# A change to a kernel

A Trainium2 kernel in raw Bass. Each change is traced through the code before it is run; then its result is given, and at the end why.

## The inputs

The reference program's inputs, by name, type and shape:

~~~text
x: float32 [4, 256, 256]
ctx_512: float32 [4, 256, 64]
mask_SxS2_bk1: bool [256, 256]
mask_BxS2_bf0: bool [4, 256]
g_xattn: float32 [2]
g_ffn: float32 [2]
L0_xattn_Wq: float32 [64, 64]
L0_xattn_Wk: float32 [64, 64]
L0_xattn_gamma_raw: float32 []
L0_ffn_gate_up_proj: float32 [4, 256, 512]
L0_ffn_down_proj: float32 [4, 256, 256]
L1_xattn_Wq: float32 [64, 64]
L1_xattn_bq: float32 [64]
L1_xattn_Wk: float32 [64, 64]
L1_xattn_bk: float32 [64]
L1_ffn_gate_w: float32 [256, 64]
L1_ffn_w_gate: float32 [64, 256, 96]
L1_ffn_w_up: float32 [64, 256, 96]
L1_ffn_w_down: float32 [64, 96, 256]
~~~

## The kernel

This version passes the check below. Parts that the changes do not touch are left out, as marked.

~~~python
from contextlib import ExitStack
import concourse.bass as bass
from concourse import mybir
F32 = mybir.dt.float32
U8 = mybir.dt.uint8
BF16 = mybir.dt.bfloat16
F16 = mybir.dt.float16
I32 = mybir.dt.int32
U32 = mybir.dt.uint32
ALU = mybir.AluOpType
ACT = mybir.ActivationFunctionType
P = 128
# ... lines 13 to 29 left out
def gated_layers_kernel(nc, x, ctx_in, mask_ss, mask_bs, g_xattn, g_ffn, wq0, wk0, gamma_raw, gate_up, down,
                        wq1, bq1, wk1, bk1, router_w, w_gate_up, w_down, out):
    B, S, D = x.shape
    C = ctx_in.shape[2]
    NT = B * S // P
    HB = S // P
    NE0, _, GU = gate_up.shape
    I0 = GU // 2
    KC = D // P
    IC = I0 // P
# ... lines 40 to 46 stand in the diff
    SCORE_SCALE = float(C) ** -0.5
    x_f = x.rearrange("b s d -> (b s) d").rearrange("(t p) d -> p t d", p=P)
    out_f = out.rearrange("b s d -> (b s) d").rearrange("(t p) d -> p t d", p=P)
    ctx_f = ctx_in.rearrange("b s d -> (b s) d").rearrange("(t p) d -> p t d", p=P)
    ROW = D + NE
# ... lines 52 to 57 left out
    with ExitStack() as stack:
        def sb(name, shape, dt=F32):
            return stack.enter_context(nc.sbuf_tensor(name, shape, dt))
        def sem(name):
            return stack.enter_context(nc.semaphore(name))
        ident = sb("ident", [P, P])
        xs = sb("xs", [P, NT, D])
# ... lines 65 to 75 left out
        scores = sb("scores", [P, NT, S])
# ... lines 77 to 93 left out
        a_scale = sb("a_scale", [P, NT])
        a_shift = sb("a_shift", [P, NT])
        base = sb("base", [P, NT, D])
        xn = sb("xn", [P, NT, D])
        xn_t = sb("xn_t", [P, KC, T])
        gu_w = sb("gu_w", [P, NE0, KC, GU])
        down_w = sb("down_w", [P, NE0, IC, D])
        silu0 = sb("silu0", [P, 2, IC * TE])
        up0 = sb("up0", [P, 2, IC * TE])
        h0_t = sb("h0_t", [P, 2, IC, TE])
        y0_t = sb("y0_t", [P, KC, T])
# ... lines 105 to 110 left out
        router = sb("router", [P, KC, NE])
        logits = sb("logits", [P, NT, NE])
# ... lines 113 to 121 left out
        before = sb("before", [P, P], BF16)
# ... lines 123 to 126 left out
        first_row = sb("first_row", [P, NE])
# ... lines 128 to 130 left out
        x_rows = sb("x_rows", [P, NT, ROW])
# ... lines 132 to 164 left out
        diag = xn_t[:].rearrange("p k t -> p (k t)").rearrange("p (n k j) -> p n k j", n=2, k=TOP_K_EXPERTS)
        picks = [t[:].rearrange("p t s -> p (t s)") for t in (sim, work, adj, base)]
        psum = stack.enter_context(nc.psum_tensor("psum", [P, N_BANKS, BANK], F32))
# ... lines 168 to 174 stand in the diff
        pen_step, pen_ready = sem("pen_step"), sem("pen_ready")
        sig_ready, adj_ready = sem("sig_ready"), sem("adj_ready")
        base_ready = sem("base_ready")
        var_ready, rstd_ready, shift_ready = sem("var_ready"), sem("rstd_ready"), sem("shift_ready")
        top8_ready, rest_ready = sem("top8_ready"), sem("rest_ready")
        ab_ready = sem("ab_ready")
        xn_ready = sem("xn_ready")
        h0_ready = sem("h0_ready")
        ebias_ready, exp_ready, dead_ready = sem("ebias_ready"), sem("exp_ready"), sem("dead_ready")
        l_neg_ready, e_ready, rw_ready = sem("l_neg_ready"), sem("e_ready"), sem("rw_ready")
        consts_ready, rows_ready, rows_cleared = sem("consts_ready"), sem("rows_ready"), sem("rows_cleared")
        x3_ready, x_rows_ready = sem("x3_ready"), sem("x_rows_ready")
# ... lines 187 to 189 left out
        w_landed = [sem(f"w_landed{n}") for n in range(W_RING)]
        scattered = [sem(f"scattered{n}") for n in range(Y_RING)]
        xt_filled, xt_copied, gu_filled = sem("xt_filled"), sem("xt_copied"), sem("gu_filled")
        silu1_ready, h_ready, y_filled, y_ready = sem("silu1_ready"), sem("h_ready"), sem("y_filled"), sem("y_ready")
        over_x, over_target_ready = sem("over_x"), sem("over_target_ready")
        over_begun = sem("over_begun")
        picks_landed = [sem(f"picks_landed{n}") for n in range(K_RING)]
        diag_ready, picks_summed = sem("diag_ready"), sem("picks_summed")
        out_ready, stored = sem("out_ready"), sem("stored")
        fills = []
        def add_fill(name, engine):
# ... lines 201 to 206 stand in the diff
        F_SIM[0], F_SIM[1] = add_fill("sim", "dve"), add_fill("sim", "act")
        F_CTX[1] = add_fill("ctx", "act")
        F_PROJ[0, 1], F_PROJ[1, 1] = add_fill("q0", "act"), add_fill("k0", "act")
        F_SIM[2], F_SIM[3] = add_fill("sim", "act"), add_fill("sim", "act")
# ... lines 211 to 255 stand in the diff
            who = fills[i][1]
            n = sum(1 for f in fills[:i + 1] if f[1] == who)
# ... lines 258 to 264 stand in the diff
            return range(0, NT) if b is None else range(b * HB, (b + 1) * HB)
        def span(b):
# ... lines 267 to 273 stand in the diff
            return src.rearrange("p (g e) -> p e g", e=NE0) if permuted else src
        def need(eng, semaphore, n):
            if not (isinstance(n, int) and n <= 0):
                eng.wait_ge(semaphore, n)
# ... lines 278 to 285 left out
        def _(sp):
# ... lines 287 to 329 left out
            with sp.Fori(0, total_over) as j:
                first = sp.value_load(over_first[0:1, bass.ds(j, 1)], min_val=0, max_val=NE * T)
# ... lines 332 to 354 left out
        def _(pool):
# ... lines 356 to 374 left out
            pool.tensor_scalar(pen_s[:], mask_s8[:], MASKED, None, ALU.mult).then_inc(pen_step, 1)
            pool.wait_ge(ld["mb"], 16)
            pool.tensor_scalar(pen_b[:], mask_b8[:], MASKED, None, ALU.mult).then_inc(pen_step, 1)
            pool.wait_ge(pen_step, 3)
            for b in range(B):
                for h in range(HB):
                    pool.tensor_tensor(pen[:, b * HB + h], pen_s[:, h], pen_b[:, b], ALU.add).then_inc(pen_ready, 1)
            def inverse_deviation(n, b):
                tiles, count = span(b), layernorm_count(n, b)
                pool.wait_ge(var_ready, count)
# ... lines 385 to 396 stand in the diff
            pool.wait_ge(coef_ready, 1)
            pool.wait_ge(shift_ready, 1)
# ... lines 399 to 413 stand in the diff
                    t = b * HB + h
                    if n == 0:
                        pool.wait_ge(rows_cleared, 16)
                        pool.wait_ge(place_ready, b + 1)
                        pool.wait_ge(x_rows_ready, HB * (b + 1))
                    pool.indirect_dma_start(rows_dram, bass.IndirectOffsetOnAxis(ap=place_at[:, t, k:k + 1], axis=0),
# ... lines 420 to 435 stand in the diff
                pool.wait_ge(y_ready, e + 1)
                for i in range(SUBS):
                    pool.indirect_dma_start(picks_dram, bass.IndirectOffsetOnAxis(ap=target[0:SLOTS, e % T_RING, i:i + 1], axis=0),
# ... lines 439 to 441 left out
            with pool.Fori(0, total_over) as j:
                pool.wait_ge(y_ready, j + (UNITS + 1))
                pool.wait_ge(over_target_ready, j + 1)
                pool.sem_inc(over_begun, 1)
# ... lines 446 to 449 left out
        def _(pe):
            def begin(i):
                if i >= N_BANKS:
                    emptied(pe, i - N_BANKS)
# ... lines 454 to 463 left out
            def query_times_key(layer, fill, b):
                begin(fill[b])
                for h in range(HB):
                    t = b * HB + h
                    last = pe.matmul(bank(fill[b])[:, h * S:(h + 1) * S], proj_t[:, 2 * layer, t * P:(t + 1) * P],
                                     proj_t[:, 2 * layer + 1, b * S:(b + 1) * S], start=True, stop=True)
                last.then_inc(bank_filled, 1)
# ... lines 471 to 488 left out
            for w in (2, 3):
                for half in range(2):
                    project(w, half)
# ... lines 492 to 499 stand in the diff
                pe.wait_ge(adj_ready, HB * (b + 1))
                for h in range(HB):
                    for m in range(HB):
                        last = pe.transpose(bank(i)[:, h * S + m * P:h * S + (m + 1) * P],
                                            adj[:, b * HB + m, h * P:(h + 1) * P], ident[:])
                last.then_inc(bank_filled, 1)
            def transpose_normed(fill, rows, ready, b):
                i = fill[b]
                begin(i)
                pe.wait_ge(ready, HB * (b + 1))
                for k in range(KC):
                    for h in range(HB):
                        last = pe.transpose(bank(i)[:, k * S + h * P:k * S + (h + 1) * P],
# ... lines 513 to 538 stand in the diff
                    for k in range(KC):
                        t = b * HB + h
                        last = pe.transpose(bank(i)[:, h * D + k * P:h * D + (k + 1) * P],
                                            y0_t[:, k, t * P:(t + 1) * P], ident[:])
                last.then_inc(bank_filled, 1)
            def router_logits(b):
                i = F_LOGIT[b]
                emptied(pe, F_XNT2[b])
                begin(i)
                for h in range(HB):
                    t = b * HB + h
                    for k in range(KC):
# ... lines 551 to 588 stand in the diff
                pe.wait_ge(chosen_ready, b + 1)
                for h in range(HB):
                    t = b * HB + h
                    at = bank(i)[:, h * NE:(h + 1) * NE]
                    for n in range(t):
# ... lines 594 to 608 stand in the diff
            for t in range(NT):
                last = pe.matmul(bank(F_COUNT)[:, 0:NE], ones_b[:], chosen[:, t, :], start=t == 0, stop=t == NT - 1)
            last.then_inc(bank_filled, 1)
            begin(F_OVER)
            pe.wait_ge(over_diag_ready, 1)
            pe.matmul(bank(F_OVER)[:, 0:3 * P], ones_f[:], over_diag[:].rearrange("p n j -> p (n j)"), start=True, stop=True).then_inc(bank_filled, 1)
# ... lines 615 to 688 left out
        def _(act):
            def filled(i):
                act.wait_ge(bank_filled, i + 1)
            def copy_ctx(half):
                filled(F_CTX[half])
                act.copy(ctx_t[:, half * HALF:(half + 1) * HALF], bank(F_CTX[half])[0:C, :]).then_inc(evac["act"], 1)
            def copy_projection(w, half):
                i = F_PROJ[w, half]
                filled(i)
                dst = proj_t[:, w, half * HALF:(half + 1) * HALF]
                if w < 2:
                    act.copy(dst, bank(i)[0:C, :]).then_inc(evac["act"], 1)
                else:
# ... lines 702 to 708 stand in the diff
            copy_ctx(1)
            copy_projection(0, 1)
            copy_projection(1, 1)
            copy_scaled(sim, F_SIM, 2, SIM_SCALE)
            copy_scaled(sim, F_SIM, 3, SIM_SCALE)
# ... lines 714 to 731 stand in the diff
                    dst, ready = (x_rows[:, t, 0:D], x_rows_ready) if n == 3 else (xn[:, t], xn_ready)
                    act.activation(dst, xs[:, t], ACT.Identity, bias=shift[:, n, t:t + 1], scale=rstd[:, n, t:t + 1]).then_inc(ready, 1)
            def evacuate_xnt(fill, permuted, b):
# ... lines 735 to 755 stand in the diff
                    act.activation(work[:, t], work[:, t], ACT.Exp, bias=exp_bias[:, t:t + 1], scale=rstd[:, 2, t:t + 1],
# ... lines 757 to 763 stand in the diff
                    act.activation(e_val[:, t], logits[:, t], ACT.Exp, bias=l_neg[:, t:t + 1]).then_inc(e_ready, 1)
            def finish_x3(b):
# ... lines 766 to 816 stand in the diff
            total_over = load_over(act)
            def silu_gate(e):
                act.wait_ge(gu_filled, e + 1)
                need(act, h_ready, e - 1)
                act.activation(silu1[:, e % 2], psum[0:I1, 2 + e % 2, 0:CAP], ACT.Silu).then_inc(silu1_ready, 1)
            def copy_y(e):
# ... lines 823 to 825 left out
                act.copy(y_slots[0:SLOTS, n].rearrange("p i d -> p (i d)"), psum[0:SLOTS, 4 + e % 2, 0:SUBS * D]).then_inc(y_ready, 1)
# ... lines 827 to 839 left out
        def _(dve):
# ... lines 841 to 845 left out
            def filled(i):
                dve.wait_ge(bank_filled, i + 1)
            def statistics(n, b):
                tiles, both = tiles_of(b), span(b)
                for t in tiles:
                    last = dve.bn_stats(stats[:, t], xs[:, t])
                link(last)
                for t in tiles:
                    last = dve.bn_aggr(mv[:, n, t], stats[:, t])
                link(last)
                dve.tensor_scalar(neg_mean[:, n, both], mv[:, n, both, 0], -1.0, None, ALU.mult)
                dve.tensor_scalar(var_eps[:, n, both], mv[:, n, both, 1], EPS, None, ALU.add).then_inc(var_ready, 1)
            filled(F_W)
            dve.tensor_copy(w_t[:].rearrange("p w c -> p (w c)"), bank(F_W)[0:C, 0:4 * C]).then_inc(evac["dve"], 1)
            filled(F_PROJ[1, 0])
            dve.tensor_copy(proj_t[:, 1, 0:HALF], bank(F_PROJ[1, 0])[0:C, :]).then_inc(evac["dve"], 1)
# ... lines 862 to 871 stand in the diff
                        dve.max(top8[:, t, r], (work if r else sim)[:, t]).then_inc(top8_ready, 1)
                    if r < ROUNDS - 1:
# ... lines 874 to 886 stand in the diff
            link(dve.tensor_tensor(coef[:, 0:1], tg[:, 0:1], gam[:], ALU.mult))
            link(dve.tensor_scalar(coef[:, 1:2], coef[:, 0:1], 0.5, None, ALU.mult))
            dve.tensor_tensor(coef[:, 2:3], tg[:, 0:1], coef[:, 0:1], ALU.subtract).then_inc(coef_ready, 1)
            def mix_adjacencies(b):
# ... lines 891 to 897 stand in the diff
                                              op0=ALU.mult, op1=ALU.add))
            def add_layer0(b):
# ... lines 900 to 909 stand in the diff
                                                    op0=ALU.subtract, op1=ALU.mult)
                link(last)
# ... lines 912 to 915 left out
                for t in tiles:
                    dve.scalar_tensor_tensor(out=exp_bias[:, t:t + 1], in0=row_max[:, t:t + 1], scalar=-1.0,
                                             in1=rstd[:, 2, t:t + 1], op0=ALU.mult, op1=ALU.mult).then_inc(ebias_ready, 1)
            def add_softmax(b):
# ... lines 920 to 932 left out
            def choose_experts(b):
                tiles, both = tiles_of(b), span(b)
                emptied(dve, F_LOGIT[b])
                for t in tiles:
                    last = dve.max(l_top[:, t], logits[:, t])
                link(last)
                dve.tensor_scalar(l_neg[:, both], l_top[:, both, 0], -1.0, None, ALU.mult).then_inc(l_neg_ready, 1)
                for t in tiles:
                    last = dve.match_replace(logits_left[:, t], l_top[:, t], logits[:, t], REMOVED)
                link(last)
                dve.tensor_scalar(chosen[:, both], logits_left[:, both], REMOVED / 2, None, ALU.is_lt).then_inc(chosen_ready, 1)
            def place_rows(b):
# ... lines 945 to 949 left out
                link(last)
                for t in tiles:
# ... lines 952 to 958 stand in the diff
                    last = dve.max(place8[:, t], place[:, t])
                link(last)
                dve.tensor_scalar(place_at[:, both], place8[:, both], -1.0, None, ALU.add).then_inc(place_ready, 1)
            def router_weights(b):
                tiles, both = tiles_of(b), span(b)
                dve.wait_ge(e_ready, tiles.stop)
                dve.wait_ge(chosen_ready, b + 1)
                for t in tiles:
                    last = dve.scalar_tensor_tensor(out=e_val[:, t], in0=chosen[:, t], scalar=1.0, in1=e_val[:, t], op0=ALU.mult,
                                                    op1=ALU.mult, accum_out=e_sum[:, t:t + 1])
                link(last)
                link(dve.reciprocal(e_scale[:, both], e_sum[:, both]))
                link(dve.tensor_scalar(e_scale[:, both], e_scale[:, both], tg[:, 3:4], None, ALU.mult))
                dve.tensor_tensor(rw[:, both], e_val[:, both], e_scale[:, both].rearrange("p (t a) -> p t a", a=1).to_broadcast([P, HB, NE]),
                                  ALU.mult).then_inc(rw_ready, 1)
            def pick_weights(b):
                dve.wait_ge(rw_ready, b + 1)
                for t in tiles_of(b):
                    for k in range(TOP_K_EXPERTS):
# ... lines 978 to 1020 stand in the diff
            dve.tensor_scalar(n_over[:], bank(F_COUNT)[:, 0:NE], 1.0, -1.0, ALU.max, ALU.add).then_inc(evac["dve"], 1)
            emptied(dve, F_COUNT)
# ... lines 1023 to 1125 left out
~~~

## The check

Each version is built for the chip and then run in the instruction-level simulator with its race detector on. The run must end, and the outputs must be finite and agree with the reference within bounds. A version can fail by a data race, a semaphore race, a deadlock, NaN or inf, wrong values, a read of memory that it has not written, or a refusal by the build. The simulator fills memory that was never written with NaN and refuses most reads of bytes that still belong to an earlier tile.

## Change 1, to the kernel above

~~~diff
--- before.py
+++ after.py
@@ -40,7 +40,7 @@
     T = B * S
     NE, I1, _ = w_down.shape
     HALF = T // 2
-    TE = HALF // NE0
+    TE = S // NE0
     TOPK = max(1, int(S * TOP_K_RATIO))
     ROUNDS = -(-TOPK // 8)
     SIM_SCALE = 1.0 / (float(C // HEADS0) ** 0.5 * HEADS0)
@@ -168,7 +168,8 @@
         ld = {n: sem("ld_" + n) for n in ("x", "ctx", "w", "bias", "gates", "ms", "mb", "gu", "down", "router")}
         ident_zero, ident_ready = sem("ident_zero"), sem("ident_ready")
         bank_filled = sem("bank_filled")
-        evac = {who: sem(who + "_evac") for who in ("act", "dve")}
+        evac = {who: sem(who + "_evac") for who in ("act", "dve", "score", "adjt", "xnt", "yt", "xnt2", "logit", "rank", "gu", "gu_dve", "down")}
+        down_step, silu0_ready = sem("down_step"), sem("silu0_ready")
         tanh_ready = sem("tanh_ready")
         coef_ready = sem("coef_ready")
         dve_step = sem("dve_step")
@@ -201,6 +202,13 @@
             fills.append((name, engine))
             return len(fills) - 1
         F_CTX, F_PROJ, F_SIM, F_SCORE = {}, {}, {}, {}
+        F_ADJT, F_XNT, F_YT, F_XNT2, F_LOGIT, F_RANK = {}, {}, {}, {}, {}, {}
+        F_GU, F_DOWN = {}, {}
+        def add_fills(*names):
+            homes = {"score": F_SCORE, "adjt": F_ADJT, "xnt": F_XNT, "yt": F_YT, "xnt2": F_XNT2, "logit": F_LOGIT, "rank": F_RANK,
+                     "gu": F_GU, "gu_dve": F_GU, "down": F_DOWN}
+            for name, n in names:
+                homes[name][n] = add_fill(name, name)
         F_CTX[0] = add_fill("ctx", "act")
         F_W = add_fill("w", "dve")
         F_PROJ[0, 0], F_PROJ[1, 0] = add_fill("q0", "act"), add_fill("k0", "dve")
@@ -211,45 +219,15 @@
         for w in (2, 3):
             for half in range(2):
                 F_PROJ[w, half] = add_fill("proj", "act")
-        for b in range(B):
-            F_SCORE[b] = add_fill("score", "act")
-        F_ADJT, F_XNT, F_YT, F_XNT2, F_LOGIT = {}, {}, {}, {}, {}
-        F_GATE, F_UP, F_DOWN = {}, {}, {}
-        def add_gate_up_fills(q):
-            F_GATE[q], F_UP[q] = add_fill("gate", "act"), add_fill("up", "act")
-        def add_down_fill(q):
-            F_DOWN[q] = add_fill("down", "act")
-        for fill, name, who in ((F_ADJT, "adjt", "dve"), (F_XNT, "xnt", "act")):
-            for b in (0, 1):
-                fill[b] = add_fill(name, who)
-        for q in range(NE0):
-            if q == NE0 - 1:
-                F_ADJT[2] = add_fill("adjt", "dve")
-            add_gate_up_fills(q)
-            if q:
-                add_down_fill(q - 1)
-        add_down_fill(NE0 - 1)
-        F_XNT[2] = add_fill("xnt", "act")
-        F_ADJT[3] = add_fill("adjt", "dve")
-        F_YT[0], F_YT[1] = add_fill("yt", "dve"), add_fill("yt", "dve")
-        F_XNT[3] = add_fill("xnt", "act")
-        add_gate_up_fills(NE0)
-        for q in range(NE0 + 1, 2 * NE0 - 1):
-            add_gate_up_fills(q)
-            add_down_fill(q - 1)
-        F_XNT2[0], F_XNT2[1] = add_fill("xnt2", "act"), add_fill("xnt2", "act")
-        add_gate_up_fills(2 * NE0 - 1)
-        F_LOGIT[0], F_LOGIT[1] = add_fill("logit", "act"), add_fill("logit", "act")
-        add_down_fill(2 * NE0 - 2)
-        add_down_fill(2 * NE0 - 1)
-        F_RANK = {}
-        F_RANK[0], F_RANK[1] = add_fill("rank", "dve"), add_fill("rank", "dve")
-        F_YT[2], F_YT[3] = add_fill("yt", "dve"), add_fill("yt", "dve")
-        F_XNT2[2], F_LOGIT[2] = add_fill("xnt2", "act"), add_fill("logit", "act")
-        F_XNT2[3] = add_fill("xnt2", "act")
-        F_RANK[2] = add_fill("rank", "dve")
-        F_LOGIT[3] = add_fill("logit", "act")
-        F_RANK[3] = add_fill("rank", "dve")
+        add_fills(("adjt", 0), ("score", 0), ("score", 1), ("xnt", 0), ("score", 2),
+                  ("gu", 0), ("gu", 1), ("gu", 2), ("adjt", 1), ("gu", 3), ("down", 0),
+                  ("score", 3), ("yt", 0), ("xnt", 1),
+                  ("gu", 4), ("gu", 5), ("gu", 6), ("gu", 7), ("down", 1),
+                  ("xnt2", 0), ("logit", 0), ("yt", 1), ("adjt", 2), ("rank", 0), ("xnt", 2),
+                  ("gu_dve", 8), ("gu_dve", 9), ("gu_dve", 10), ("gu_dve", 11), ("down", 2),
+                  ("xnt2", 1), ("logit", 1), ("yt", 2), ("rank", 1), ("adjt", 3), ("xnt", 3),
+                  ("gu_dve", 12), ("gu_dve", 13), ("xnt2", 2), ("gu_dve", 14), ("logit", 2), ("gu_dve", 15), ("rank", 2), ("down", 3),
+                  ("yt", 3), ("xnt2", 3), ("logit", 3), ("rank", 3))
         F_COUNT = add_fill("count", "dve")
         F_OVER = add_fill("over", "dve")
         def emptied(eng, i):
@@ -258,7 +236,7 @@
             eng.wait_ge(evac[who], n)
         def bank(i):
             return psum[:, i % N_BANKS, :]
-        LAYERNORMS = ((0, None), (1, 0), (1, 1), (1, 2), (1, 3), (2, 0), (2, 1), (3, 0), (3, 1), (2, 2), (2, 3), (3, 2), (3, 3))
+        LAYERNORMS = ((0, None), (1, 0), (1, 1), (2, 0), (3, 0), (1, 2), (2, 1), (3, 1), (1, 3), (2, 2), (3, 2), (2, 3), (3, 3))
         def layernorm_count(n, b):
             return LAYERNORMS.index((n, b)) + 1
         def tiles_of(b):
@@ -267,7 +245,7 @@
             return slice(tiles_of(b).start, tiles_of(b).stop)
         def xn_t_view(k, b, permuted):
             if permuted:
-                return xn_t[:, k].rearrange("p (f e b g) -> p f e b g", f=2, e=NE0, b=B // 2)[:, b // 2, :, b % 2, :]
+                return xn_t[:, k, b * S:(b + 1) * S].rearrange("p (e g) -> p e g", e=NE0)
             return xn_t[:, k, b * S:(b + 1) * S]
         def xn_bank_view(i, k, permuted):
             src = bank(i)[:, k * S:(k + 1) * S]
@@ -385,12 +363,10 @@
                 pool.tensor_tensor(rstd[:, n, tiles], var_eps[:, n, tiles], minus_half[:, tiles], ALU.pow).then_inc(rstd_ready, 1)
                 pool.wait_ge(rstd_ready, count)
                 pool.tensor_tensor(shift[:, n, tiles], neg_mean[:, n, tiles], rstd[:, n, tiles], ALU.mult).then_inc(shift_ready, 1)
-            def up_times_silu(half, experts):
-                for e in experts:
-                    q = half * NE0 + e
-                    emptied(pool, F_UP[q])
-                    if q >= 2:
-                        pool.wait_ge(bank_filled, F_DOWN[q - 2] + 1)
+            def up_times_silu(*which):
+                for q in which:
+                    emptied(pool, F_GU[q])
+                    need(pool, down_step, q - 1)
                     pool.tensor_tensor(h0_t[:, q % 2].rearrange("p i t -> p (i t)"), silu0[:, q % 2], up0[:, q % 2],
                                        ALU.mult).then_inc(h0_ready, 1)
             inverse_deviation(0, None)
@@ -399,15 +375,12 @@
             pool.tensor_scalar(a_scale[:], rstd[:, 0], coef[:, 2:3], 1.0, ALU.mult, ALU.add).then_inc(ab_ready, 1)
             pool.tensor_scalar(a_shift[:], shift[:, 0], coef[:, 2:3], None, ALU.mult).then_inc(ab_ready, 1)
             inverse_deviation(1, 0)
+            up_times_silu(0, 1, 2, 3)
             inverse_deviation(1, 1)
-            up_times_silu(0, range(NE0))
-            for n, b in ((1, 2), (1, 3), (2, 0), (2, 1)):
-                inverse_deviation(n, b)
-            up_times_silu(1, (0,))
+            inverse_deviation(2, 0)
+            up_times_silu(4, 5, 6, 7)
             inverse_deviation(3, 0)
-            up_times_silu(1, (1,))
-            inverse_deviation(3, 1)
-            up_times_silu(1, (2, 3))
+            inverse_deviation(1, 2)
             def place_rows(b, picked_from, picked_to):
                 for n in range(picked_from, picked_to):
                     h, k = n // TOP_K_EXPERTS, n % TOP_K_EXPERTS
@@ -420,16 +393,23 @@
                                             x_rows[:, t, :], None).then_inc(placed[b], 16)
             PICKS = HB * TOP_K_EXPERTS
             place_rows(0, 0, 2)
+            inverse_deviation(2, 1)
+            place_rows(0, 2, 9)
+            inverse_deviation(3, 1)
+            place_rows(0, 9, PICKS)
+            place_rows(1, 0, 3)
+            inverse_deviation(1, 3)
+            place_rows(1, 3, 5)
             inverse_deviation(2, 2)
-            place_rows(0, 2, 4)
+            place_rows(1, 5, 10)
+            inverse_deviation(3, 2)
+            place_rows(1, 10, PICKS)
+            place_rows(2, 0, 3)
             inverse_deviation(2, 3)
-            place_rows(0, 4, 10)
-            inverse_deviation(3, 2)
-            place_rows(0, 10, 13)
+            place_rows(2, 3, 9)
             inverse_deviation(3, 3)
-            place_rows(0, 13, PICKS)
-            for b in range(1, B):
-                place_rows(b, 0, PICKS)
+            place_rows(2, 9, PICKS)
+            place_rows(3, 0, PICKS)
             total_over = load_over(pool)
             def scatter(e):
                 n = e % Y_RING
@@ -492,8 +472,6 @@
             for w in (2, 3):
                 for half in range(2):
                     emptied(pe, F_PROJ[w, half])
-            for b in range(B):
-                query_times_key(1, F_SCORE, b)
             def transpose_adj(b):
                 i = F_ADJT[b]
                 begin(i)
@@ -513,26 +491,31 @@
                                             rows[:, b * HB + h, k * P:(k + 1) * P], ident[:])
                 last.then_inc(bank_filled, 1)
             def expert_down0(q):
-                i = F_DOWN[q]
-                begin(i)
+                b, e = q // NE0, q % NE0
+                i = F_DOWN[b]
+                if e == 0:
+                    begin(i)
                 pe.wait_ge(h0_ready, q + 1)
                 for hc in range(KC):
                     for ic in range(IC):
-                        last = pe.matmul(bank(i)[:, hc * TE:(hc + 1) * TE], down_w[:, q % NE0, ic, hc * P:(hc + 1) * P],
+                        c = (e * KC + hc) * TE
+                        last = pe.matmul(bank(i)[:, c:c + TE], down_w[:, e, ic, hc * P:(hc + 1) * P],
                                          h0_t[:, q % 2, ic, :], start=ic == 0, stop=ic == IC - 1)
-                last.then_inc(bank_filled, 1)
+                last.then_inc(down_step, 1)
+                if e == NE0 - 1:
+                    pe.sem_inc(bank_filled, 1)
             def expert_gate_up0(q):
-                half, e = q // NE0, q % NE0
-                for part, fill in enumerate((F_GATE[q], F_UP[q])):
-                    begin(fill)
+                b, e = q // NE0, q % NE0
+                begin(F_GU[q])
+                for part in range(2):
                     for ic in range(IC):
                         for k in range(KC):
-                            c = part * I0 + ic * P
-                            last = pe.matmul(bank(fill)[:, ic * TE:(ic + 1) * TE], gu_w[:, e, k, c:c + P],
-                                             xn_t[:, k, half * HALF + e * TE:half * HALF + (e + 1) * TE], start=k == 0, stop=k == KC - 1)
-                    last.then_inc(bank_filled, 1)
+                            c, at = part * I0 + ic * P, (part * IC + ic) * TE
+                            last = pe.matmul(bank(F_GU[q])[:, at:at + TE], gu_w[:, e, k, c:c + P],
+                                             xn_t[:, k, b * S + e * TE:b * S + (e + 1) * TE], start=k == 0, stop=k == KC - 1)
+                last.then_inc(bank_filled, 1)
             def transpose_y0(b):
-                emptied(pe, F_DOWN[b // 2 * NE0 + NE0 - 1])
+                emptied(pe, F_DOWN[b])
                 i = F_YT[b]
                 begin(i)
                 for h in range(HB):
@@ -551,38 +534,6 @@
                         last = pe.matmul(bank(i)[:, h * NE:(h + 1) * NE], xn_t[:, k, t * P:(t + 1) * P], router[:, k, :],
                                          start=k == 0, stop=k == KC - 1)
                 last.then_inc(bank_filled, 1)
-            transpose_adj(0)
-            transpose_adj(1)
-            transpose_normed(F_XNT, xn, xn_ready, 0)
-            transpose_normed(F_XNT, xn, xn_ready, 1)
-            pe.wait_ge(ld["gu"], 16 * NE0)
-            pe.wait_ge(ld["down"], 16 * NE0)
-            emptied(pe, F_XNT[1])
-            for q in range(NE0):
-                if q == NE0 - 1:
-                    transpose_adj(2)
-                expert_gate_up0(q)
-                if q:
-                    expert_down0(q - 1)
-            expert_down0(NE0 - 1)
-            transpose_normed(F_XNT, xn, xn_ready, 2)
-            transpose_adj(3)
-            transpose_y0(0)
-            transpose_y0(1)
-            transpose_normed(F_XNT, xn, xn_ready, 3)
-            emptied(pe, F_XNT[3])
-            expert_gate_up0(NE0)
-            for q in range(NE0 + 1, 2 * NE0 - 1):
-                expert_gate_up0(q)
-                expert_down0(q - 1)
-            transpose_normed(F_XNT2, x_rows, x_rows_ready, 0)
-            transpose_normed(F_XNT2, x_rows, x_rows_ready, 1)
-            expert_gate_up0(2 * NE0 - 1)
-            pe.wait_ge(ld["router"], 16)
-            router_logits(0)
-            router_logits(1)
-            expert_down0(2 * NE0 - 2)
-            expert_down0(2 * NE0 - 1)
             def rank_rows(b):
                 i = F_RANK[b]
                 begin(i)
@@ -594,15 +545,72 @@
                         pe.matmul(at, ones_b[:], chosen[:, n, :], start=n == 0, stop=False)
                     last = pe.matmul(at, before[:], chosen[:, t, :], start=t == 0, stop=True)
                 last.then_inc(bank_filled, 1)
+            transpose_adj(0)
+            query_times_key(1, F_SCORE, 0)
+            query_times_key(1, F_SCORE, 1)
+            transpose_normed(F_XNT, xn, xn_ready, 0)
+            query_times_key(1, F_SCORE, 2)
+            pe.wait_ge(ld["gu"], 16 * NE0)
+            pe.wait_ge(ld["down"], 16 * NE0)
+            emptied(pe, F_XNT[0])
+            expert_gate_up0(0)
+            expert_gate_up0(1)
+            expert_down0(0)
+            expert_gate_up0(2)
+            expert_down0(1)
+            transpose_adj(1)
+            expert_gate_up0(3)
+            expert_down0(2)
+            expert_down0(3)
+            query_times_key(1, F_SCORE, 3)
+            transpose_y0(0)
+            transpose_normed(F_XNT, xn, xn_ready, 1)
+            emptied(pe, F_XNT[1])
+            expert_gate_up0(4)
+            expert_gate_up0(5)
+            expert_down0(4)
+            expert_gate_up0(6)
+            expert_down0(5)
+            expert_gate_up0(7)
+            expert_down0(6)
+            expert_down0(7)
             pe.wait_ge(consts_ready, 9)
+            transpose_normed(F_XNT2, x_rows, x_rows_ready, 0)
+            pe.wait_ge(ld["router"], 16)
+            router_logits(0)
+            transpose_y0(1)
+            transpose_adj(2)
             rank_rows(0)
+            transpose_normed(F_XNT, xn, xn_ready, 2)
+            emptied(pe, F_XNT[2])
+            expert_gate_up0(8)
+            expert_gate_up0(9)
+            expert_down0(8)
+            expert_gate_up0(10)
+            expert_down0(9)
+            expert_gate_up0(11)
+            expert_down0(10)
+            expert_down0(11)
+            transpose_normed(F_XNT2, x_rows, x_rows_ready, 1)
+            router_logits(1)
+            transpose_y0(2)
             rank_rows(1)
-            transpose_y0(2)
+            transpose_adj(3)
+            transpose_normed(F_XNT, xn, xn_ready, 3)
+            emptied(pe, F_XNT[3])
+            expert_gate_up0(12)
+            expert_gate_up0(13)
+            expert_down0(12)
+            transpose_normed(F_XNT2, x_rows, x_rows_ready, 2)
+            expert_gate_up0(14)
+            expert_down0(13)
+            router_logits(2)
+            expert_gate_up0(15)
+            expert_down0(14)
+            rank_rows(2)
+            expert_down0(15)
             transpose_y0(3)
-            transpose_normed(F_XNT2, x_rows, x_rows_ready, 2)
-            router_logits(2)
             transpose_normed(F_XNT2, x_rows, x_rows_ready, 3)
-            rank_rows(2)
             router_logits(3)
             rank_rows(3)
             begin(F_COUNT)
@@ -702,7 +710,7 @@
                     act.activation(dst, bank(i)[0:C, :], ACT.Identity, bias=bias1[:, w - 2:w - 1]).then_inc(evac["act"], 1)
             def copy_scaled(dst, fill, b, scale):
                 filled(fill[b])
-                act.mul(dst[:, span(b)].rearrange("p h s -> p (h s)"), bank(fill[b]), scale).then_inc(evac["act"], 1)
+                act.mul(dst[:, span(b)].rearrange("p h s -> p (h s)"), bank(fill[b]), scale).then_inc(evac["score" if fill is F_SCORE else "act"], 1)
             copy_ctx(0)
             copy_projection(0, 0)
             copy_scaled(sim, F_SIM, 1, SIM_SCALE)
@@ -714,18 +722,13 @@
             act.wait_ge(ld["gates"], 48)
             act.activation(tg[:], gates[:, 0:4], ACT.Tanh).then_inc(tanh_ready, 1)
             act.activation(gam[:], gates[:, 4:5], ACT.Sigmoid).then_inc(tanh_ready, 1)
-            for b in range(B):
+            def sigmoids(b):
                 emptied(act, F_SIM[b])
                 act.activation(adj[:, span(b)], sim[:, span(b)], ACT.Sigmoid).then_inc(sig_ready, 1)
-            act.wait_ge(ld["bias"], 32)
-            for w in (2, 3):
-                for half in range(2):
-                    copy_projection(w, half)
-            for b in range(B):
-                copy_scaled(scores, F_SCORE, b, SCORE_SCALE)
-            act.wait_ge(ab_ready, 2)
-            for t in range(NT):
-                act.activation(base[:, t], xs[:, t], ACT.Identity, bias=a_shift[:, t:t + 1], scale=a_scale[:, t:t + 1]).then_inc(base_ready, 1)
+            def scale_x(b):
+                act.wait_ge(ab_ready, 2)
+                for t in tiles_of(b):
+                    act.activation(base[:, t], xs[:, t], ACT.Identity, bias=a_shift[:, t:t + 1], scale=a_scale[:, t:t + 1]).then_inc(base_ready, 1)
             def normalise(n, b):
                 act.wait_ge(shift_ready, layernorm_count(n, b))
                 for t in tiles_of(b):
@@ -735,21 +738,22 @@
                 filled(fill[b])
                 for k in range(KC):
                     last = act.copy(xn_t_view(k, b, permuted), xn_bank_view(fill[b], k, permuted))
-                last.then_inc(evac["act"], 1)
-            def evacuate_down(q):
-                filled(F_DOWN[q])
-                half, e = q // NE0, q % NE0
+                last.then_inc(evac["xnt" if fill is F_XNT else "xnt2"], 1)
+            def evacuate_down(b):
+                filled(F_DOWN[b])
                 for k in range(KC):
-                    last = act.copy(y0_t[:, k, half * HALF:(half + 1) * HALF].rearrange("p (n e) -> p e n", e=NE0)[:, e],
-                                    bank(F_DOWN[q])[:, k * TE:(k + 1) * TE])
-                last.then_inc(evac["act"], 1)
-            def silu_and_up0(q):
-                filled(F_GATE[q])
-                if q >= 2:
-                    act.wait_ge(h0_ready, q - 1)
-                act.activation(silu0[:, q % 2], bank(F_GATE[q])[:, 0:IC * TE], ACT.Silu).then_inc(evac["act"], 1)
-                filled(F_UP[q])
-                act.copy(up0[:, q % 2], bank(F_UP[q])[:, 0:IC * TE]).then_inc(evac["act"], 1)
+                    last = act.copy(y0_t[:, k, b * S:(b + 1) * S].rearrange("p (n e) -> p e n", e=NE0),
+                                    bank(F_DOWN[b]).rearrange("p (e k n) -> p k e n", k=KC, e=NE0)[:, k])
+                last.then_inc(evac["down"], 1)
+            def silu_and_up0(*which):
+                for q in which:
+                    filled(F_GU[q])
+                    need(act, h0_ready, q - 1)
+                    silu = act.activation(silu0[:, q % 2], bank(F_GU[q])[:, 0:IC * TE], ACT.Silu)
+                    if q < 2 * NE0:
+                        act.copy(up0[:, q % 2], bank(F_GU[q])[:, IC * TE:2 * IC * TE]).then_inc(evac["gu"], 1)
+                    else:
+                        silu.then_inc(silu0_ready, 1)
             def exp_scores(b):
                 for t in tiles_of(b):
                     act.wait_ge(ebias_ready, t + 1)
@@ -757,7 +761,7 @@
                                    accum_out=row_sum[:, t:t + 1]).then_inc(exp_ready, 1)
             def copy_logits(b):
                 filled(F_LOGIT[b])
-                act.copy(logits[:, span(b)].rearrange("p h n -> p (h n)"), bank(F_LOGIT[b])[:, 0:HB * NE]).then_inc(evac["act"], 1)
+                act.copy(logits[:, span(b)].rearrange("p h n -> p (h n)"), bank(F_LOGIT[b])[:, 0:HB * NE]).then_inc(evac["logit"], 1)
             def exp_logits(b):
                 act.wait_ge(l_neg_ready, b + 1)
                 for t in tiles_of(b):
@@ -766,51 +770,72 @@
                 act.wait_ge(dead_ready, b + 1)
                 for t in tiles_of(b):
                     act.activation(x3[:, t], xs[:, t], ACT.Identity, bias=dead_nan[:, t:t + 1]).then_inc(x3_ready, 1)
-            for b in (0, 1):
-                normalise(1, b)
-            for b in (0, 1):
-                evacuate_xnt(F_XNT, True, b)
-            for q in range(NE0):
-                silu_and_up0(q)
-                if q:
-                    evacuate_down(q - 1)
-            evacuate_down(NE0 - 1)
+            sigmoids(0)
+            act.wait_ge(ld["bias"], 32)
+            for w in (2, 3):
+                for half in range(2):
+                    copy_projection(w, half)
+            sigmoids(1)
+            scale_x(0)
+            copy_scaled(scores, F_SCORE, 0, SCORE_SCALE)
+            copy_scaled(scores, F_SCORE, 1, SCORE_SCALE)
+            normalise(1, 0)
+            evacuate_xnt(F_XNT, True, 0)
+            sigmoids(2)
+            sigmoids(3)
+            act.preload_act_table(ACT.Silu)
+            copy_scaled(scores, F_SCORE, 2, SCORE_SCALE)
+            scale_x(1)
+            silu_and_up0(0, 1, 2, 3)
+            normalise(1, 1)
+            evacuate_down(0)
+            copy_scaled(scores, F_SCORE, 3, SCORE_SCALE)
+            evacuate_xnt(F_XNT, True, 1)
+            silu_and_up0(4, 5)
             act.preload_act_table(ACT.Exp)
-            for b in (2, 3):
-                normalise(1, b)
-                evacuate_xnt(F_XNT, True, b)
             exp_scores(0)
+            act.preload_act_table(ACT.Silu)
+            silu_and_up0(6, 7)
+            scale_x(2)
+            evacuate_down(1)
+            normalise(3, 0)
+            evacuate_xnt(F_XNT2, False, 0)
+            copy_logits(0)
+            scale_x(3)
+            normalise(1, 2)
+            evacuate_xnt(F_XNT, True, 2)
+            silu_and_up0(8, 9)
+            act.preload_act_table(ACT.Exp)
             exp_scores(1)
             act.preload_act_table(ACT.Silu)
-            silu_and_up0(NE0)
-            silu_and_up0(NE0 + 1)
-            evacuate_down(NE0)
-            normalise(3, 0)
-            silu_and_up0(NE0 + 2)
-            evacuate_down(NE0 + 1)
+            silu_and_up0(10, 11)
             normalise(3, 1)
-            evacuate_xnt(F_XNT2, False, 0)
+            evacuate_down(2)
             evacuate_xnt(F_XNT2, False, 1)
-            silu_and_up0(2 * NE0 - 1)
-            copy_logits(0)
             copy_logits(1)
-            evacuate_down(2 * NE0 - 2)
-            evacuate_down(2 * NE0 - 1)
+            normalise(1, 3)
+            evacuate_xnt(F_XNT, True, 3)
             act.preload_act_table(ACT.Exp)
+            exp_scores(2)
             exp_logits(0)
             exp_logits(1)
-            exp_scores(2)
-            exp_scores(3)
+            act.preload_act_table(ACT.Silu)
+            silu_and_up0(12, 13)
+            normalise(3, 2)
+            evacuate_xnt(F_XNT2, False, 2)
+            silu_and_up0(14)
+            copy_logits(2)
+            silu_and_up0(15)
+            act.preload_act_table(ACT.Exp)
+            evacuate_down(3)
             finish_x3(0)
             finish_x3(1)
-            normalise(3, 2)
-            evacuate_xnt(F_XNT2, False, 2)
+            exp_scores(3)
             finish_x3(2)
             normalise(3, 3)
-            copy_logits(2)
             evacuate_xnt(F_XNT2, False, 3)
+            copy_logits(3)
             exp_logits(2)
-            copy_logits(3)
             exp_logits(3)
             finish_x3(3)
             act.preload_act_table(ACT.Silu)
@@ -862,10 +887,10 @@
             filled(F_SIM[0])
             dve.tensor_scalar(sim[:, 0:HB, :].rearrange("p h s -> p (h s)"), bank(F_SIM[0]), SIM_SCALE, None,
                               ALU.mult).then_inc(evac["dve"], 1)
-            def keep_top(b):
+            def keep_top(b, first, end):
                 emptied(dve, F_SIM[b])
                 tiles = range(b * HB, (b + 1) * HB)
-                for r in range(ROUNDS):
+                for r in range(first, end):
                     for t in tiles:
                         if r:
                             dve.wait_ge(rest_ready, t % HB + 1 + HB * ((ROUNDS - 1) * b + r - 1))
@@ -874,13 +899,15 @@
                         for t in tiles:
                             dve.wait_ge(top8_ready, t % HB + 1 + HB * (ROUNDS * b + r))
                             dve.match_replace(work[:, t], top8[:, t, r], (work if r else sim)[:, t], REMOVED).then_inc(rest_ready, 1)
+                if end < ROUNDS:
+                    return
                 dve.wait_ge(top8_ready, HB * ROUNDS * (b + 1))
                 dve.wait_ge(sig_ready, b + 1)
                 for t in tiles:
                     kth = top8[:, t, (TOPK - 1) // 8, (TOPK - 1) % 8:(TOPK - 1) % 8 + 1]
                     dve.scalar_tensor_tensor(out=adj[:, t], in0=sim[:, t], scalar=kth, in1=adj[:, t], op0=ALU.is_ge,
                                              op1=ALU.mult).then_inc(adj_ready, 1)
-            keep_top(0)
+            keep_top(0, 0, ROUNDS)
             dve.wait_ge(ld["x"], 16)
             statistics(0, None)
             dve.wait_ge(tanh_ready, 2)
@@ -891,7 +918,7 @@
                 two = span(b)
                 filled(F_ADJT[b])
                 dve.tensor_tensor(adj[:, two].rearrange("p h s -> p (h s)"), adj[:, two].rearrange("p h s -> p (h s)"),
-                                  bank(F_ADJT[b]), ALU.add).then_inc(evac["dve"], 1)
+                                  bank(F_ADJT[b]), ALU.add).then_inc(evac["adjt"], 1)
                 emptied(dve, F_ADJT[b])
                 dve.wait_ge(base_ready, HB * (b + 1))
                 link(dve.scalar_tensor_tensor(out=xs[:, two], in0=adj[:, two], scalar=coef[:, 1:2], in1=base[:, two],
@@ -900,10 +927,19 @@
                 filled(F_YT[b])
                 dve.scalar_tensor_tensor(out=xs[:, span(b)].rearrange("p h s -> p (h s)"), in0=bank(F_YT[b]),
                                          scalar=tg[:, 2:3], in1=xs[:, span(b)].rearrange("p h s -> p (h s)"),
-                                         op0=ALU.mult, op1=ALU.add).then_inc(evac["dve"], 1)
+                                         op0=ALU.mult, op1=ALU.add).then_inc(evac["yt"], 1)
                 emptied(dve, F_YT[b])
+            def up_times_silu(*which):
+                for q in which:
+                    dve.wait_ge(silu0_ready, q - 2 * NE0 + 1)
+                    dve.wait_ge(down_step, q - 1)
+                    dve.tensor_tensor(h0_t[:, q % 2].rearrange("p i t -> p (i t)"), silu0[:, q % 2], bank(F_GU[q])[:, IC * TE:2 * IC * TE],
+                                      ALU.mult).then_inc(h0_ready, 1)
+                    dve.sem_inc(evac["gu_dve"], 1)
             def masked_scores(b):
                 tiles = tiles_of(b)
+                dve.wait_ge(pen_ready, HB * (b + 1))
+                emptied(dve, F_SCORE[b])
                 dve.wait_ge(rstd_ready, layernorm_count(2, b))
                 for t in tiles:
                     last = dve.scalar_tensor_tensor(out=work[:, t], in0=xs[:, t], scalar=mv[:, 2, t, 0:1], in1=scores[:, t],
@@ -952,7 +988,7 @@
                     dve.tensor_scalar(x_rows[:, t, D:ROW].bitcast(U32), order[:, t], -1.0, token_end[:, t:t + 1], ALU.mult, ALU.add)
                 filled(F_RANK[b])
                 dve.tensor_tensor(place[:, both], bank(F_RANK[b])[:, 0:HB * NE].rearrange("p (h e) -> p h e", h=HB),
-                                  first_row[:].rearrange("p (a e) -> p a e", a=1).to_broadcast([P, HB, NE]), ALU.add).then_inc(evac["dve"], 1)
+                                  first_row[:].rearrange("p (a e) -> p a e", a=1).to_broadcast([P, HB, NE]), ALU.add).then_inc(evac["rank"], 1)
                 emptied(dve, F_RANK[b])
                 link(dve.tensor_tensor(place[:, both], place[:, both], chosen[:, both], ALU.mult))
                 for t in tiles:
@@ -978,43 +1014,63 @@
                         last = dve.scalar_tensor_tensor(out=picked[:, t % 4, k], in0=order[:, t], scalar=float(TOP_K_EXPERTS - k), in1=rw[:, t],
                                                         op0=ALU.is_equal, op1=ALU.mult, accum_out=pick_w[:, t, k:k + 1])
                 link(last)
-            keep_top(1)
-            for b in (0, 1):
-                mix_adjacencies(b)
-                statistics(1, b)
-            keep_top(2)
+            def softmax_and_statistics(b):
+                add_softmax(b)
+                statistics(3, b)
+            keep_top(1, 0, 2)
+            mix_adjacencies(0)
+            statistics(1, 0)
+            keep_top(1, 2, ROUNDS)
+            keep_top(2, 0, 1)
+            mix_adjacencies(1)
+            statistics(1, 1)
+            keep_top(2, 1, 4)
+            add_layer0(0)
+            statistics(2, 0)
+            keep_top(2, 4, 5)
+            masked_scores(0)
+            keep_top(2, 5, 7)
+            softmax_and_statistics(0)
+            keep_top(2, 7, ROUNDS)
+            choose_experts(0)
             mix_adjacencies(2)
             statistics(1, 2)
-            keep_top(3)
+            place_rows(0)
+            add_layer0(1)
+            statistics(2, 1)
+            keep_top(3, 0, 1)
+            masked_scores(1)
+            up_times_silu(8)
+            keep_top(3, 1, 2)
+            up_times_silu(9)
+            softmax_and_statistics(1)
+            keep_top(3, 2, 3)
+            up_times_silu(10)
+            keep_top(3, 3, 4)
+            up_times_silu(11)
+            keep_top(3, 4, 6)
+            choose_experts(1)
+            keep_top(3, 6, 7)
+            place_rows(1)
+            keep_top(3, 7, ROUNDS)
+            add_layer0(2)
             mix_adjacencies(3)
             statistics(1, 3)
-            for b in (0, 1):
-                add_layer0(b)
-                statistics(2, b)
-            dve.wait_ge(pen_ready, NT)
-            emptied(dve, F_SCORE[B - 1])
-            masked_scores(0)
-            masked_scores(1)
-            for b in (0, 1):
-                add_softmax(b)
-                statistics(3, b)
-            choose_experts(0)
-            choose_experts(1)
-            place_rows(0)
-            place_rows(1)
-            for b in (2, 3):
-                add_layer0(b)
-                statistics(2, b)
+            statistics(2, 2)
             masked_scores(2)
+            softmax_and_statistics(2)
+            up_times_silu(12, 13)
+            router_weights(0)
+            router_weights(1)
+            up_times_silu(14)
+            choose_experts(2)
+            up_times_silu(15)
+            place_rows(2)
+            add_layer0(3)
+            statistics(2, 3)
             masked_scores(3)
-            for b in (2, 3):
-                add_softmax(b)
-                statistics(3, b)
-            choose_experts(2)
-            router_weights(0)
-            place_rows(2)
+            softmax_and_statistics(3)
             choose_experts(3)
-            router_weights(1)
             place_rows(3)
             filled(F_COUNT)
             dve.tensor_copy(counts[:], bank(F_COUNT)[:, 0:NE])
~~~

### Trace

1. The diff, hunk by hunk.
- `TE = S // NE0` halves TE; shapes of `silu0`, `up0`, `h0_t` shrink.
- New `evac` keys, and new semaphores `down_step`, `silu0_ready`.
- `add_fills` fixes a new fill order; gate and up share a bank (`F_GU`), and four experts share a down bank (`F_DOWN[b]`).
- `LAYERNORMS` is reordered, and `xn_t_view` is now per batch.
- Pool: `up_times_silu` waits on `down_step` and covers q = 0..7; the schedule is new.
- PE: `expert_down0` ends in `pe.sem_inc(bank_filled, 1)`; `expert_gate_up0`, `transpose_y0` and the schedule change.
- ACT: new `evac` keys, `sigmoids`, `scale_x`, `evacuate_down(b)`, `silu_and_up0`, new schedule.
- DVE: `keep_top` is split by rounds; a new `up_times_silu` reads PSUM and ends in `dve.sem_inc(evac["gu_dve"], 1)`; `masked_scores` gains two waits.

2. Sizes. `F_GU` runs to q = 15 with B = 4, so NE0 = 4. `act.mul` moves a whole bank into HB·S elements, so HB·S = 512, S = 256, HB = 2. `xs` and `adj` add elementwise, so D = 256 and KC = 2. TE goes from 128 to 64. The down bank takes NE0·KC·TE = 512 columns, and the last `c` is (3·2+1)·64 = 448, ending at 512. The gate/up bank needs 2·IC·64, equal to the old IC·128 that held one bank. Everything fits. About ten more semaphores is small against the 256 on the core, of which some are reserved.

3. Fill numbers. The setup fills are 0..14: ctx0, W, two projections, sim0 (the four sim, ctx1, q0, k0 give 4..10), and four projections at 11..14. The new ones are adjt0 15, score0 16, score1 17, xnt0 18, score2 19, gu0 20, gu1 21, gu2 22, adjt1 23, gu3 24, down0 25, score3 26, yt0 27, xnt1 28, gu4..7 29..32, down1 33, xnt2_0 34, logit0 35, yt1 36, adjt2 37, rank0 38, xnt2 39, gu8..11 40..43, down2 44. The PE schedule raises `bank_filled` in this order: the increment for down0 comes in `expert_down0(3)`, after gu3 in program order. The counts agree with the list.

4. Early `begin` of the down fill: does it deadlock? `expert_down0(0)` runs after gu1 and does `begin(25)`, which waits for fill 17 (score1). ACT copies score1 before `normalise(1, 0)`, so it is met. `begin(33)` needs down0 emptied; ACT runs `evacuate_down(0)` before `evacuate_xnt(F_XNT, True, 1)`. `begin(44)` needs yt1 (36), which DVE empties in `add_layer0(1)` ahead of `up_times_silu(8)`. Bank 1 for fill 25 is not shared with fills 22..24 (banks 6, 7, 0). No cycle here.

5. Accumulation in shared banks. Each group in the down bank opens with `start=ic == 0` and finishes before the next group opens. A later `first_mm` clears bits but not data, and no finished group accumulates again. The gate/up groups behave alike, so the values survive.

6. The increment for the down fill. The lines are `last.then_inc(down_step, 1)` and then, for e = 3, `pe.sem_inc(bank_filled, 1)`. Nothing stands between them: no `pe.wait_ge(down_step, ...)` and no drain. The Trainium skill, page "PSUM — Partial Sum Buffer", states that semaphore operations execute on the sequencer, which only waits for earlier instructions to be dispatched, so such an increment can fire with the matmul in flight. Does anything else order the reader? `evacuate_down(0)` does `filled(F_DOWN[0])`, that is `bank_filled >= 26`, then `act.copy` from bank 1. Before it, ACT runs `silu_and_up0(0, 1, 2, 3)`, which waits for `bank_filled >= 25` (gu3's last matmul) and `h0_ready >= 2`. `normalise(1, 1)` waits for `shift_ready >= 3`; pool issues that after `up_times_silu(3)`, whose wait is `down_step >= 2`, covering down(0) and down(1) only. The matmuls of `expert_down0(2)` and `(3)` come after gu3 and are covered by no completion that ACT waits on. They write columns 256..511 of bank 1, and the copy for k = 0 reads columns 256..319 and 384..447. A TensorE write and a ScalarE read of the same bank have no completion edge: a data race.

7. The same increment as a counter. At the `sem_inc` in `expert_down0(3)`, is gu3's increment to 25 already in? PE waited for `h0_ready >= 4`, which follows pool's `emptied(pool, F_GU[3])`, ACT's `filled(24)`, and so the increment to 25. The value 26 therefore comes from the `sem_inc` alone at that point, since score3's increment follows later in PE order. The wait is unambiguous; the defect is that value 26 carries no completion of the down matmuls.

8. The ACT side for q < 8. `silu` and the `up0` copy run on one queue, and only the copy increments `evac["gu"]`. Both read the bank from one engine, and ScalarE's queue is strict FIFO. Pool reads `silu0` and `up0` after that count. The overwrite of slot q % 2 waits on `h0_ready >= q - 1`. For `h0_t`, q = 2 waits on `down_step >= 1`, the completion of down(0), its reader. That closes both slots.

9. DVE `up_times_silu`, q = 8. It waits for `silu0_ready >= 1`, so ACT's read of bank 0 (fill 40) is complete and the two engines do not collide; `down_step >= 7` frees slot 0. It has one PSUM tensor input, which is legal. `h0_ready` moves from pool to DVE: down(6) complete does not imply pool's q = 7 product is complete, but ACT's silu(8) follows `filled(40)`, and PE passed `h0_ready >= 8` in `expert_down0(7)` first. The count is ordered. Then `dve.sem_inc(evac["gu_dve"], 1)` follows with no wait on `h0_ready`, a second sequencer increment. Fill 48 (rank1) reuses bank 0 through `begin(48)`. PE has already waited for `h0_ready >= 12` in `expert_down0(11)`, which is the completion of that read. Fills 49..51 are covered the same way, and for q = 12..15 the reusing fills come after `expert_down0(15)` or after the matching down. This one closes through `h0_ready`.

10. LAYERNORMS order. DVE statistics run (0), (1,0), (1,1), (2,0), (3,0), (1,2), (2,1), (3,1), (1,3), (2,2), (3,2), (2,3), (3,3). Pool's `inverse_deviation` calls follow the same order as the tuple. `keep_top` splits keep batches in sequence, so `top8_ready` and `rest_ready` counts hold. The moved waits `pen_ready` and `emptied(F_SCORE[b])` reappear per batch in `masked_scores`.

11. Reuse of `xn_t`. `evacuate_xnt(F_XNT2, False, 0)` overwrites columns 0..255, read by gu0..3; `filled(34)` follows their completion. Batches no longer interleave in `xn_t`, so later batches are untouched. The bodies of `add_softmax` and the tail units are left out and are not traced.

12. Weighing. The schedule checks traced show no cycle up to fill 25, and shapes and operands are legal. The first fault is step 6: at `evacuate_down(0)` the ScalarE read of bank 1 has no completion edge to the matmuls of down(2) and down(3), on every schedule. A semaphore complaint about the bare `sem_inc` is possible but ranks lower, given step 7. The forecast is a data race on the down bank.

Verdict before the run: it fails with a data race (chance of passing: 17 in 100).

### Result

The version failed with a data race.

~~~text
PsumBankConflict: PSUM bank conflict (core 0): Activation READ(psum) and the earlier PE WRITE(psum) both use PSUM bank 1, partitions 0-31, and nothing orders them: the earlier instruction is PE instruction #94 and engine Activation is only synchronized with PE instructions through #86.
Prior Instruction I-1412 :  PE Matmult out=[dt.float32@psum_set+960:[[4096, 128], [1, 64]]] in=[dt.float32@h0_t_set+192:[[256, 128], [1, 64]], dt.float32@down_w_set+1920:[[2048, 128], [1, 128]]] start_tensor_calc=False stop_tensor_calc=True tile_size=(128, 128) tile_position=(0, 0)  update:S[down_step]++1
Current Instruction I-3029 : ACT TensorCopy wait:S[bank_filled]>=26 out=[dt.float32@y0_t_set:[[2048, 128], [1, 4], [4, 64]]] in=[dt.float32@psum_set+512:[[4096, 128], [128, 4], [1, 64]]] 
~~~

## Trying a fix

Step 6 found it: PE instruction #94 updates `down_step`, while ACT's wait `bank_filled` >= 26 is met by the bare `pe.sem_inc` and covers PE only through #86. The increment needs a completion wait before it; the bare `dve.sem_inc(evac["gu_dve"], 1)` gets one too.

~~~diff
--- before.py
+++ after.py
@@ -504,4 +504,5 @@
                 last.then_inc(down_step, 1)
                 if e == NE0 - 1:
+                    pe.wait_ge(down_step, q + 1)
                     pe.sem_inc(bank_filled, 1)
             def expert_gate_up0(q):
@@ -936,4 +937,5 @@
                     dve.tensor_tensor(h0_t[:, q % 2].rearrange("p i t -> p (i t)"), silu0[:, q % 2], bank(F_GU[q])[:, IC * TE:2 * IC * TE],
                                       ALU.mult).then_inc(h0_ready, 1)
+                    dve.wait_ge(h0_ready, q + 1)
                     dve.sem_inc(evac["gu_dve"], 1)
             def masked_scores(b):
~~~

`down_step` reaches q + 1 only when the matmuls of that expert are complete, so `bank_filled` now carries them to ACT. `h0_ready` does the same for the DVE read; pool's eight increments come first. Both waits are met by work already issued on the same engine, so no cycle is added and no count changes. The remaining risk is a second fault in the new schedule or in left-out lines that the early stop hid. Chance of passing: 83 in 100.

The patched version passed the check.

The passing run confirms the two waits together. Neither hunk was run alone, and the patched version was not run on a chip. The PE wait cures the fault. By step 9 the DVE wait adds order that `h0_ready` already gave, so it is a precaution. Each wait holds its own queue: PE after every fourth down expert, and DVE after each product for q = 8..15. The new fill order stays.

## Why change 1 failed

The rule is on the page "PSUM — Partial Sum Buffer" of the Trainium skill: an increment attached to the matmul fires at its completion, while one on a sequencer instruction waits only for earlier dispatch. Before the change, `last.then_inc(bank_filled, 1)` stood on the last down matmul and protected the bank. On a chip an overlap could raise `PSUM_COLLISION` and return wrong reads, even for disjoint columns of one bank (not run).

The trace in hindsight. Step 6 decided it and holds. The message bears out bank 1 and the wait for 26 of that step, and the last offset, 448, of step 2.

Steps 2 to 4 inferred the sizes and eight banks; the strides in the message agree. Step 8 took ScalarE's FIFO queue as completion order for `silu0`; the patched version keeps those lines and passes, which settles nothing about the chip.

The trace named no second fault, and the run shows none. Step 7 looked only at fill 25; the bank conflict was what was reported. At fill 58 the bare increment may come before the one of `rank_rows(2)`, since the `h0_ready` wait in `expert_down0(15)` covers PE only through gu15, so `filled(F_RANK[2])` could pass too early. The PE wait of the patch orders that count too, because matmuls complete in program order. Step 9's closing through `h0_ready` holds on recount, since fills 48..51, 59, 60, 62 and 64 begin after the covering wait. The patched version adds a DVE wait there, so that closing alone is not run.

To carry over. When a change moves a "bank filled" increment off the last matmul onto a standalone `sem_inc`, check that the issuing engine first waits for that matmul to complete (by its completion semaphore or a drain), or that every reader of the bank has another path to that completion.
